# Splitting the expert scatter-accumulate into a main and a side DRAM table, with the side table folded into yacc on the Vector engine during the expert loop

A Trainium2 kernel in raw Bass, reviewed for correctness before it was run.

## The reference

~~~python
import numpy as np
import jax
import jax.numpy as jnp
def _softmax(x, axis=-1):
    return jax.nn.softmax(x, axis=axis)
def _gelu(x):
    return jax.nn.gelu(x, approximate=True)
def _silu(x):
    return jax.nn.silu(x)
def _sigmoid(x):
    return jax.nn.sigmoid(x)
def _layernorm(x, axis=-1, eps=1e-05):
    m = jnp.mean(x, axis=axis, keepdims=True)
    v = jnp.var(x, axis=axis, keepdims=True)
    return (x - m) / jnp.sqrt(v + eps)
def _scatter_add(tgt, idx, src, axis=0):
    return tgt.at[idx].add(src)
def _segment_sum(src, seg, n):
    return jax.ops.segment_sum(src, seg, n)
kernel_name = 'mk_seq_postln_d1_jaxref_r8_bf8295'
def setup_inputs(seed: int=0):
    np.random.seed(seed)
    _w = jnp.asarray
    def _L0_attn_setup():
        import jax, jax.numpy as jnp
        import numpy as np
        B, T, D_MODEL = (2, 256, 256)
        N_HEADS, D_HEAD = (16, 128)
        MAX_SEQ_LEN = 256
        LOGIT_SOFTCAP = 50.0
        EPS = 1e-06
        def precompute_rope(dim, max_seq_len, theta=10000.0):
            freqs = 1.0 / theta ** (np.arange(0, dim, 2, dtype=np.float32) / dim)
            t = np.arange(max_seq_len, dtype=np.float32)
            angles = np.outer(t, freqs)
            return (jnp.asarray(np.cos(angles)), jnp.asarray(np.sin(angles)))
        def rmsnorm(x, w):
            return x * jax.lax.rsqrt(jnp.mean(x * x, axis=-1, keepdims=True) + EPS) * w
        def apply_rope(x, cos, sin):
            n = x.shape[1]
            x1, x2 = (x[..., ::2], x[..., 1::2])
            c = cos[:n][None, :, None, :]
            s = sin[:n][None, :, None, :]
            out = jnp.stack([x1 * c - x2 * s, x1 * s + x2 * c], axis=-1)
            return out.reshape(x.shape)
        key = jax.random.key(seed)
        ks = jax.random.split(key, 6)
        x = jax.random.normal(ks[0], (B, T, D_MODEL), dtype=jnp.float32)
        wq = 0.02 * jax.random.normal(ks[1], (N_HEADS * D_HEAD, D_MODEL), dtype=jnp.float32)
        wk = 0.02 * jax.random.normal(ks[2], (N_HEADS * D_HEAD, D_MODEL), dtype=jnp.float32)
        wv = 0.02 * jax.random.normal(ks[3], (N_HEADS * D_HEAD, D_MODEL), dtype=jnp.float32)
        wo = 0.02 * jax.random.normal(ks[4], (D_MODEL, N_HEADS * D_HEAD), dtype=jnp.float32)
        q_norm_w = jnp.ones((D_HEAD,), dtype=jnp.float32)
        k_norm_w = jnp.ones((D_HEAD,), dtype=jnp.float32)
        rope_cos, rope_sin = precompute_rope(D_HEAD, MAX_SEQ_LEN)
        return {'x': x, 'wq': wq, 'wk': wk, 'wv': wv, 'wo': wo, 'q_norm_w': q_norm_w, 'k_norm_w': k_norm_w, 'rope_cos': rope_cos, 'rope_sin': rope_sin}
    _L0_attn_in = _L0_attn_setup()
    def _L0_ffn_setup():
        import jax, jax.numpy as jnp
        import numpy as np
        B, S, H = (1, 128, 256)
        I = 176
        E = 32
        K = 6
        G = 8
        TG = 3
        NSH = 2
        SCALE = 16.0
        C = 48
        def _moe_forward(x3, gate_w, w_gate_up, w_down, ws_gate_up, ws_down):
            b, s, h = x3.shape
            x = x3.reshape(-1, h)
            T = x.shape[0]
            logits = x @ gate_w.T
            grouped = logits.reshape(T, G, E // G)
            group_scores = jnp.max(grouped, axis=-1)
            _, group_idx = jax.lax.top_k(group_scores, TG)
            group_keep = jnp.zeros((T, G), bool).at[jnp.arange(T)[:, None], group_idx].set(True)
            masked = jnp.where(group_keep[..., None], grouped, 0.0)
            scores = masked.reshape(T, E)
            probs = jax.nn.softmax(scores.astype(jnp.float32), axis=-1)
            topk_w, topk_idx = jax.lax.top_k(probs, K)
            topk_w = topk_w * SCALE
            flat_e = topk_idx.reshape(-1)
            tok_idx = jnp.repeat(jnp.arange(T), K)
            oh = jax.nn.one_hot(flat_e, E, dtype=jnp.int32)
            pos = jnp.take_along_axis(jnp.cumsum(oh, axis=0) - 1, flat_e[:, None], axis=1)[:, 0]
            valid = pos < C
            slot = jnp.where(valid, flat_e * C + pos, E * C)
            buf = jnp.zeros((E * C + 1, h), x.dtype).at[slot].set(x[tok_idx])
            xb = buf[:E * C].reshape(E, C, h)
            gu = jnp.einsum('ech,ehf->ecf', xb, w_gate_up)
            g, u = jnp.split(gu, 2, axis=-1)
            act = jax.nn.silu(g) * u
            yb = jnp.einsum('eci,eih->ech', act, w_down)
            yflat = jnp.concatenate([yb.reshape(E * C, h), jnp.zeros((1, h), yb.dtype)], axis=0)
            y_pairs = yflat[slot].reshape(T, K, h)
            out = jnp.einsum('tk,tkh->th', topk_w.astype(x.dtype), y_pairs)
            gu_s = x @ ws_gate_up
            gs, us = jnp.split(gu_s, 2, axis=-1)
            out = out + jax.nn.silu(gs) * us @ ws_down
            return out.reshape(b, s, h)
        key = jax.random.key(seed)
        ks = jax.random.split(key, 6)
        s = 0.02
        return {'hidden_states': jax.random.normal(ks[0], (B, S, H), jnp.float32), 'gate_w': jax.random.normal(ks[1], (E, H), jnp.float32) * s, 'w_gate_up': jax.random.normal(ks[2], (E, H, 2 * I), jnp.float32) * s, 'w_down': jax.random.normal(ks[3], (E, I, H), jnp.float32) * s, 'ws_gate_up': jax.random.normal(ks[4], (H, 2 * I * NSH), jnp.float32) * s, 'ws_down': jax.random.normal(ks[5], (I * NSH, H), jnp.float32) * s}
    _L0_ffn_in = _L0_ffn_setup()
    _d = {'L0_attn_x': _L0_attn_in['x'], 'L0_attn_wq': _L0_attn_in['wq'], 'L0_attn_wk': _L0_attn_in['wk'], 'L0_attn_wv': _L0_attn_in['wv'], 'L0_attn_wo': _L0_attn_in['wo'], 'L0_attn_q_norm_w': _L0_attn_in['q_norm_w'], 'L0_attn_k_norm_w': _L0_attn_in['k_norm_w'], 'L0_attn_rope_cos': _L0_attn_in['rope_cos'], 'L0_attn_rope_sin': _L0_attn_in['rope_sin'], 'L0_ffn_gate_w': _L0_ffn_in['gate_w'], 'L0_ffn_w_gate_up': _L0_ffn_in['w_gate_up'], 'L0_ffn_w_down': _L0_ffn_in['w_down'], 'L0_ffn_ws_gate_up': _L0_ffn_in['ws_gate_up'], 'L0_ffn_ws_down': _L0_ffn_in['ws_down']}
    _x0 = _d['L0_attn_x']
    _d['L0_attn_x'] = jax.random.normal(jax.random.fold_in(jax.random.key(seed), 1), (2, 1024, 256), dtype=_x0.dtype)
    del _x0
    return _d
def reference(L0_attn_x, L0_attn_wq, L0_attn_wk, L0_attn_wv, L0_attn_wo, L0_attn_q_norm_w, L0_attn_k_norm_w, L0_attn_rope_cos, L0_attn_rope_sin, L0_ffn_gate_w, L0_ffn_w_gate_up, L0_ffn_w_down, L0_ffn_ws_gate_up, L0_ffn_ws_down):
    def _L0_attn_ref(x, wq, wk, wv, wo, q_norm_w, k_norm_w, rope_cos, rope_sin):
        import jax, jax.numpy as jnp
        import numpy as np
        B, T, D_MODEL = (2, 256, 256)
        N_HEADS, D_HEAD = (16, 128)
        MAX_SEQ_LEN = 256
        LOGIT_SOFTCAP = 50.0
        EPS = 1e-06
        def precompute_rope(dim, max_seq_len, theta=10000.0):
            freqs = 1.0 / theta ** (np.arange(0, dim, 2, dtype=np.float32) / dim)
            t = np.arange(max_seq_len, dtype=np.float32)
            angles = np.outer(t, freqs)
            return (jnp.asarray(np.cos(angles)), jnp.asarray(np.sin(angles)))
        def rmsnorm(x, w):
            return x * jax.lax.rsqrt(jnp.mean(x * x, axis=-1, keepdims=True) + EPS) * w
        def apply_rope(x, cos, sin):
            n = x.shape[1]
            x1, x2 = (x[..., ::2], x[..., 1::2])
            c = cos[:n][None, :, None, :]
            s = sin[:n][None, :, None, :]
            out = jnp.stack([x1 * c - x2 * s, x1 * s + x2 * c], axis=-1)
            return out.reshape(x.shape)
        Bx, Tx, _ = x.shape
        scale = D_HEAD ** (-0.5)
        q = (x @ wq.T).reshape(Bx, Tx, N_HEADS, D_HEAD).transpose(0, 2, 1, 3)
        k = (x @ wk.T).reshape(Bx, Tx, N_HEADS, D_HEAD).transpose(0, 2, 1, 3)
        v = (x @ wv.T).reshape(Bx, Tx, N_HEADS, D_HEAD).transpose(0, 2, 1, 3)
        q = rmsnorm(q, q_norm_w)
        k = rmsnorm(k, k_norm_w)
        q = apply_rope(q, rope_cos, rope_sin)
        k = apply_rope(k, rope_cos, rope_sin)
        scores = jnp.einsum('bhtd,bhsd->bhts', q, k) * scale
        scores = LOGIT_SOFTCAP * jnp.tanh(scores / LOGIT_SOFTCAP)
        mask = jnp.triu(jnp.ones((Tx, Tx), dtype=bool), k=1)
        scores = jnp.where(mask[None, None], -jnp.inf, scores)
        attn = jax.nn.softmax(scores, axis=-1)
        out = jnp.einsum('bhts,bhsd->bhtd', attn, v)
        out = out.transpose(0, 2, 1, 3).reshape(Bx, Tx, N_HEADS * D_HEAD)
        return out @ wo.T
    def _L0_ffn_ref(hidden_states, gate_w, w_gate_up, w_down, ws_gate_up, ws_down):
        import jax, jax.numpy as jnp
        import numpy as np
        B, S, H = (1, 128, 256)
        I = 176
        E = 32
        K = 6
        G = 8
        TG = 3
        NSH = 2
        SCALE = 16.0
        C = 48
        def _moe_forward(x3, gate_w, w_gate_up, w_down, ws_gate_up, ws_down):
            b, s, h = x3.shape
            x = x3.reshape(-1, h)
            T = x.shape[0]
            logits = x @ gate_w.T
            grouped = logits.reshape(T, G, E // G)
            group_scores = jnp.max(grouped, axis=-1)
            _, group_idx = jax.lax.top_k(group_scores, TG)
            group_keep = jnp.zeros((T, G), bool).at[jnp.arange(T)[:, None], group_idx].set(True)
            masked = jnp.where(group_keep[..., None], grouped, 0.0)
            scores = masked.reshape(T, E)
            probs = jax.nn.softmax(scores.astype(jnp.float32), axis=-1)
            topk_w, topk_idx = jax.lax.top_k(probs, K)
            topk_w = topk_w * SCALE
            flat_e = topk_idx.reshape(-1)
            tok_idx = jnp.repeat(jnp.arange(T), K)
            oh = jax.nn.one_hot(flat_e, E, dtype=jnp.int32)
            pos = jnp.take_along_axis(jnp.cumsum(oh, axis=0) - 1, flat_e[:, None], axis=1)[:, 0]
            valid = pos < C
            slot = jnp.where(valid, flat_e * C + pos, E * C)
            buf = jnp.zeros((E * C + 1, h), x.dtype).at[slot].set(x[tok_idx])
            xb = buf[:E * C].reshape(E, C, h)
            gu = jnp.einsum('ech,ehf->ecf', xb, w_gate_up)
            g, u = jnp.split(gu, 2, axis=-1)
            act = jax.nn.silu(g) * u
            yb = jnp.einsum('eci,eih->ech', act, w_down)
            yflat = jnp.concatenate([yb.reshape(E * C, h), jnp.zeros((1, h), yb.dtype)], axis=0)
            y_pairs = yflat[slot].reshape(T, K, h)
            out = jnp.einsum('tk,tkh->th', topk_w.astype(x.dtype), y_pairs)
            gu_s = x @ ws_gate_up
            gs, us = jnp.split(gu_s, 2, axis=-1)
            out = out + jax.nn.silu(gs) * us @ ws_down
            return out.reshape(b, s, h)
        return _moe_forward(hidden_states, gate_w, w_gate_up, w_down, ws_gate_up, ws_down)
    x = L0_attn_x
    x = _layernorm(x + _L0_attn_ref(x, L0_attn_wq, L0_attn_wk, L0_attn_wv, L0_attn_wo, L0_attn_q_norm_w, L0_attn_k_norm_w, L0_attn_rope_cos, L0_attn_rope_sin), axis=-1)
    x = _layernorm(x + _L0_ffn_ref(x, L0_ffn_gate_w, L0_ffn_w_gate_up, L0_ffn_w_down, L0_ffn_ws_gate_up, L0_ffn_ws_down), axis=-1)
    return x
_drawn_inputs = setup_inputs
def setup_inputs(seed=0):
    import zlib
    import numpy as np
    out = dict(_drawn_inputs(seed))
    spreads = {'L0_attn_q_norm_w': (1.0, 0.6), 'L0_attn_k_norm_w': (1.0, 0.6)}
    factors = {'L0_attn_rope_cos': 3.655,
     'L0_attn_rope_sin': 3.084,
     'L0_ffn_gate_w': 3.182,
     'L0_ffn_ws_gate_up': 2.844,
     'L0_ffn_ws_down': 2.852}
    for name, (base, spread) in spreads.items():
        noise = np.random.default_rng([zlib.crc32(name.encode()), seed]).standard_normal(out[name].shape)
        drawn = base * np.exp(spread * noise) if base else spread * noise
        out[name] = jnp.asarray(drawn.astype(out[name].dtype))
    for name, factor in factors.items():
        out[name] = (out[name] * factor).astype(out[name].dtype)
    return out
~~~

## The kernel before

This version passed the check below.

Parts that the change does not touch are left out, as marked.

~~~python
import numpy as np
import concourse.bass as bass
from concourse import mybir
from concourse.alu_op_type import AluOpType as ALU
from contextlib import ExitStack
F32 = mybir.dt.float32
F32R = mybir.dt.float32r
BF16 = mybir.dt.bfloat16
I32 = mybir.dt.int32
ACT = mybir.ActivationFunctionType
AX = mybir.AxisListType.X
P = 128
BLK = P // 32
B, T, D = 2, 1024, 256
H, DH = 16, 128
N = B * T
NT = N // P
TT = T // P
KC = D // P
CAP = 50.0
RMS_EPS, LN_EPS = 1e-6, 1e-5
E, G, TOPG, TOPK, C = 32, 8, 3, 6, 48
EG = E // G
FI = 176
FH = FI // 2
SI = 2 * FI
SFC = [(0, 128), (128, 128), (256, 96)]
ROUTE_SCALE = 16.0
LANE = 64
PAIRS = E // 2
WR = 8
XD = D + E
ACCR = N + P
ROUNDS = C // 8
NEG = -3.0e38
POS = 3.0e38
SR = 2
RING = TT
COLS = [T - P * j for j in range(TT)]
AT = [sum(COLS[:j]) for j in range(TT)]
# ... lines 41 to 43 left out
PJ = 6
UNIT_ORDER = "q0 q1 k0 k1 ss sums op0 op1 v0 op2 op3 v1".split()
BEHIND = {"sums", "op0", "op1", "op2", "op3"}
PROLOGUE = "q0 q1 k0 k1 v0 v1 ss".split()
def units(b, old=True, new=True):
    return [(b, k) for k in UNIT_ORDER if (old if k in BEHIND else new)]
UNITS_FIRST = units(0, old=False) + units(1)
UNITS_HEAD = units(0) + units(1)
UNITS_LAST = units(0) + units(1, new=False)
UNITS_TAIL = units(0, new=False)
BASE1 = len(PROLOGUE) + len(UNITS_FIRST)
BASE_TAIL = BASE1 + (H - 2) * len(UNITS_HEAD) + len(UNITS_LAST)
UNITS_ALL = BASE_TAIL + len(UNITS_TAIL)
class Head:
    def __init__(self, h, kind):
        self.h = h
        self.first, self.last = kind == "first", kind == "last"
        self.units = {"first": UNITS_FIRST, "middle": UNITS_HEAD, "last": UNITS_LAST, "tail": UNITS_TAIL}[kind]
        self.base = {"first": len(PROLOGUE), "tail": BASE_TAIL}.get(kind, (h - 1) * len(UNITS_HEAD) + BASE1)
        self.parity = {"first": len(PROLOGUE), "tail": BASE_TAIL}.get(kind, BASE1) % 2
    def unit(self, b, k):
        n = self.units.index((b, k))
        return self.base + n + 1, PJ + (self.parity + n) % 2
CONSTS = 4
PADS = 12
SHARED_UNITS = N // 512 * len(SFC)
SHARED_FIRST = 5
SHARED_SECOND = 7
SHARED_THIRD = 8
SHARED_FOURTH = 11
FILL_UP = {0: 11}
FILL_DOWN = {p: p - 1 for p in range(1, 13)}
ADDED = len(FILL_DOWN)
SLOT_TURNS = {2: 2, 5: 3}
SUM_BANKS = [0, 1, 4, 5, 6, 7, 2, 3]
def block_kernel(nc, x, xT_d, wqkv_d, wo_d, qn, kn, cos_d, sin_d, gw_d, wgu_d, wd_d, wsgu_d, wsd_d, out):
    rq_d = nc.dram_tensor("rq_rows", (B, T), F32, kind="Internal").ap()
    x1_d = nc.dram_tensor("x1_rows", (ACCR, XD), F32, kind="Internal").ap()
    acc_d = nc.dram_tensor("acc_rows", (2 * ACCR, D), F32, kind="Internal").ap()
    ctx = ExitStack()
    with ctx:
        def sb(name, shape, dt=F32):
            return ctx.enter_context(nc.sbuf_tensor(name, shape, dt))
        def sem(name):
            return ctx.enter_context(nc.semaphore(name))
        yacc = sb("yacc", [P, NT, D])
        ones = sb("ones", [P, 32])
        mhalf = sb("mhalf", [P, 2 * TT])
        ident = sb("ident", [P, P])
        stats = sb("stats", [P, NT, 6])
        mv = sb("mv", [P, NT, 2])
        lnv = sb("lnv", [P, NT])
        lnr = sb("lnr", [P, NT])
        att = ExitStack()
        def asb(name, shape, dt=F32):
            return att.enter_context(nc.sbuf_tensor(name, shape, dt))
# ... lines 100 to 158 left out
        def rsb(name, shape, dt=F32):
            return route.enter_context(nc.sbuf_tensor(name, shape, dt))
# ... lines 161 to 175 left out
        x1T = shared.enter_context(nc.sbuf_tensor("x1T", [P, KC, N], F32))
        actS = shared.enter_context(nc.sbuf_tensor("actS", [P, 3, N], F32))
# ... lines 178 to 180 left out
        ps = ctx.enter_context(nc.psum_tensor("ps", [P, 8, 512], F32))
# ... lines 182 to 202 left out
        moe_in, x1_out = sem("moe_in"), sem("x1_out")
        x1t_done, x1t_read, pads = sem("x1t_done"), sem("x1t_read"), sem("pads")
        logit_done = sem("logit_done")
        diff_done, e_done, sel_done = sem("diff_done"), sem("e_done"), sem("sel_done")
        zeros_set, zeros_out = sem("zeros_set"), sem("zeros_out")
        wts_done, wts_out = sem("wts_done"), sem("wts_out")
        selt_done, firsts_done, merge_done = sem("selt_done"), sem("firsts_done"), sem("merge_done")
        lists_done, slot_done, place_done = sem("lists_done"), sem("slot_done"), sem("place_done")
        gu_done, gu_read, act_done = sem("gu_done"), sem("gu_read"), sem("act_done")
        sd_done, sd_read, sd_added = sem("sd_done"), sem("sd_read"), sem("sd_added")
        xg_in = [sem(f"xg_in{q}") for q in range(4)]
        xbt_done, xbt_read = sem("xbt_done"), sem("xbt_read")
        ew_in = [sem(f"ew_in{k}") for k in range(WR)]
        egu_done, esil_done, eact_done = sem("egu_done"), sem("esil_done"), sem("eact_done")
        et_done, et_read = sem("et_done"), sem("et_read")
        ey_done, ey_evac, added = sem("ey_done"), sem("ey_evac"), sem("added")
        acc_in = [sem(f"acc_in{k}") for k in range(NT // 2)]
        sum_done, var2, rln2, nmr_done, norm_done, out_done = sem("sum_done"), sem("var2"), sem("rln2"), sem("nmr_done"), sem("norm_done"), sem("out_done")
        def sum_place(i):
            return ps[:, SUM_BANKS[i // 2], D * (i % 2):D * (i % 2) + D]
        def shared_bank(n):
            return 4 + 2 * (n % 2) if n < SHARED_FOURTH else 2
        block = ctx.enter_context(nc.Block())
        x_v = x.rearrange("(i p) d -> p i d", p=P)
        x1_v = x1_d[0:N, :].rearrange("(i p) d -> p i d", p=P)
        accA_v = acc_d[0:N, :].rearrange("(i p) d -> p i d", p=P)
        accB_v = acc_d[ACCR:ACCR + N, :].rearrange("(i p) d -> p i d", p=P)
        out_v = out.rearrange("(i p) d -> p i d", p=P)
        wgu_v = wgu_d.rearrange("e (c p) f -> p e c f", p=P)
        wd_v = wd_d.rearrange("e (c p) n -> p e c n", p=FH)
        @block.sync
        def _(sp):
            sp.dma_start(wraw[:, :, :, :], wqkv_d[0, :, 0:2]).then_inc(w_in, 16)
            sp.dma_start(xraw[:, 0, 0:T], xT_d[0:P, 0:T]).then_inc(xT_in[0], 16)
            sp.dma_start(wv[:, :, :], wqkv_d[0, :, 2]).then_inc(wv_in, 16)
            for c in range(KC):
                sp.dma_start(xraw[:, c, T:N], xT_d[P * c:P * c + P, T:N]).then_inc(xT_in[1], 16)
            sp.dma_start(woraw[:, :], wo_d[0]).then_inc(wo_in, 16)
            sp.dma_start(yacc[:, :, :], x_v).then_inc(x_in, 16)
            def rq_broadcast(step, b):
                sp.wait_ge(rqT_done, step + 1)
                row = rq_d[b].rearrange("(j g r) -> j g r", g=BLK, r=32)
                for g in range(BLK):
                    sp.dma_start(row[:, g, :], rqT[32 * g:32 * g + TT, :]).then_inc(rq_out, 16)
                sp.wait_ge(rq_out, step * 64 + 64)
                sp.dma_start(rqB[:, :], rq_d[b:b + 1, :].to_broadcast([P, T])).then_inc(rqB_in, 16)
            sp.wait_ge(zeros_set, 1)
            zero = pacc[:, :]
            rows = acc_d.rearrange("(p r) d -> p (r d)", p=P)
            for c0 in range(0, 2 * ACCR // P * D, T):
                cn = min(T, 2 * ACCR // P * D - c0)
                sp.dma_start(rows[:, c0:c0 + cn], zero[:, 0:cn]).then_inc(zeros_out, 16)
            sp.dma_start(x1_d[N:ACCR, :], zero[:, 0:XD]).then_inc(zeros_out, 16)
            rq_broadcast(0, 0)
            with sp.Fori(0, H - 1) as h:
                sp.wait_ge(wlo_done, h + 1)
                sp.dma_start(wraw[:, :, :, :], wqkv_d[bass.ds(h + 1, 1), :, 0:2].rearrange("o p m c d -> p (o m) c d")).then_inc(w_in, 16)
                rq_broadcast(h * B + 1, 1)
                sp.wait_ge(wv_free, h + 1)
                sp.dma_start(wv[:, :, :], wqkv_d[bass.ds(h + 1, 1), :, 2].rearrange("o p c d -> p (o c) d")).then_inc(wv_in, 16)
                sp.wait_ge(wolo_done, h + 1)
                sp.dma_start(woraw[:, :], wo_d[bass.ds(h + 1, 1)].rearrange("o p n -> p (o n)")).then_inc(wo_in, 16)
                rq_broadcast(h * B + 2, 0)
            rq_broadcast(H * B - 1, 1)
            sp.wait_ge(pj_free, UNITS_ALL)
            sp.dma_start(gwT[:, :, :], gw_d.rearrange("(c p) e -> p c e", p=P)).then_inc(moe_in, 16)
            sp.dma_start(wsgu[:, :, :], wsgu_d.rearrange("(c p) f -> p c f", p=P)).then_inc(moe_in, 16)
            for c, (f0, fn) in enumerate(SFC):
                sp.dma_start(wsd[0:fn, c, :], wsd_d[f0:f0 + fn, :]).then_inc(moe_in, 16)
            def expert_weights(p):
                sp.dma_start(wgu[:, p % WR], wgu_v[:, 2 * p:2 * p + 2]).then_inc(ew_in[p % WR], 16)
                sp.dma_start(wd[:, p % WR], wd_v[:, 2 * p:2 * p + 2]).then_inc(ew_in[p % WR], 16)
            for p in range(WR):
                if p in (1, 3):
                    b = p // 2
                    sp.wait_ge(x1_done, b + 1)
                    sp.dma_start(x1_v[:, TT * b:TT * b + TT, 0:D], yacc[:, TT * b:TT * b + TT, :]).then_inc(x1_out, 16)
                expert_weights(p)
            sp.wait_ge(wts_done, 1)
            sp.dma_start(x1_v[:, :, D:XD], wts[:, :, :]).then_inc(wts_out, 16)
            for p in range(WR, PAIRS):
                sp.wait_ge(ey_done, p - WR + 1)
                expert_weights(p)
            sp.wait_ge(added, 16 * PAIRS)
            sp.wait_ge(sd_done, NT)
            for k in range(NT // 2):
                sp.dma_start(accA[:, 2 * k:2 * k + 2, :], accA_v[:, 2 * k:2 * k + 2, :]).then_inc(acc_in[k], 16)
                sp.dma_start(accB[:, 2 * k:2 * k + 2, :], accB_v[:, 2 * k:2 * k + 2, :]).then_inc(acc_in[k], 16)
            for k in range(NT // 2):
                sp.wait_ge(norm_done, k + 1)
                sp.dma_start(out_v[:, 2 * k:2 * k + 2, :], accA[:, 2 * k:2 * k + 2, :]).then_inc(out_done, 16)
            sp.wait_ge(out_done, 16 * (NT // 2))
        @block.tensor
        def _(pe):
            mm = nc.tensor.matmul
            pe.sem_inc(pv_done, RING)
            def mm3(out_, left, right, start, stop):
                mm(out_, left[0], right[0], start=start, stop=False)
                mm(out_, left[0], right[1], start=False, stop=False)
# ... lines 302 to 304 left out
            ALL = slice(None)
            def open_unit(count):
                if not isinstance(count, int) or count > 2:
                    pe.wait_ge(pj_free, count - 2)
            def project(what, b, count, bank_no):
# ... lines 310 to 321 left out
                last.then_inc(pj_done, 1)
            def strip_sums(bank_no, c0, by_strip):
                for g in range(BLK):
                    last = mm(ps[32 * g:32 * g + 32, bank_no, c0:c0 + 32 * TT].rearrange("p (j r) -> p j r", r=32), ones[:, :],
                              by_strip[:, g], start=True, stop=True, tile_position=(0, 32 * g))
                return last
            def strips(row):
                return row.rearrange("p (j g r) -> p g j r", g=BLK, r=32)
            def sums_of_squares(step, count, bank_no):
# ... lines 331 to 335 left out
            def scores(s, b, j):
                pe.wait_ge(tanh_done, s * TT + (1 if j == 0 else j))
                buf = ps[:, 2 * (j % 2):2 * (j % 2) + 2, :].rearrange("p k n -> p (k n)")
                for t0, t1 in ([(P * j, 512), (512, T)] if j < 4 else [(P * j, T)]):
# ... lines 340 to 437 left out
            def shared_up(n):
                tc, (f0, fn) = n // 3, SFC[n % 3]
                if n >= 2:
                    pe.wait_ge(gu_read, n - 1 if n < SHARED_FOURTH else n)
                for u in range(2):
                    for k in range(KC):
# ... lines 444 to 469 left out
            def shared_down(i):
                if i % 4 == 0:
                    pe.wait_ge(act_done, 3 * (i // 4) + 3)
                if i == 0:
                    pe.wait_ge(gu_read, SHARED_UNITS)
                if 2 <= i < ADDED:
                    pe.wait_ge(sd_added, i - 1)
                place_ = ps[:, 2 + i % 2, 0:D] if i < ADDED else sum_place(i)
                for c, (f0, fn) in enumerate(SFC):
                    last = mm(place_, actS[0:fn, c, P * i:P * i + P], wsd[0:fn, c, :], start=c == 0 and i < ADDED, stop=c == 2 and i < ADDED)
                last.then_inc(sd_done, 1)
            def add_rows(k, rows, start, stop):
                return mm(ps[:, SUM_BANKS[k], :], ident[:, :], rows[:, 2 * k:2 * k + 2, :].rearrange("p i d -> p (i d)"), start=start, stop=stop)
            for n in range(1, SHARED_FIRST):
# ... lines 484 to 502 left out
            def slots_turned(n):
# ... lines 504 to 506 left out
                if n >= 2:
                    pe.wait_ge(xbt_read, n - 1 if n < 2 * KC else n)
                for r in range(4):
                    last = nc.tensor.transpose(ps[:, n % 2 if n < 2 * KC else 1, P * r:P * r + P], xg[:, 4 * q + r, P * c:P * c + P], ident[:, :])
                last.then_inc(xbt_done, 1)
            def gate_up(p):
                pe.wait_ge(ew_in[p % WR], 32 * (p // WR) + 32)
                pe.wait_ge(xbt_read, KC * (p // 4) + KC)
                if p == 0:
                    pe.wait_ge(gu_read, SHARED_FOURTH)
                if p >= 2:
                    pe.wait_ge(eact_done, p - 1)
# ... lines 519 to 533 left out
            def expert_down(p):
                pe.wait_ge(et_read, p + 1)
                if p >= 2:
                    pe.wait_ge(ey_evac, p - 1)
                for f in range(2):
                    for u in range(2):
                        last = mm(ps[LANE * u:LANE * u + LANE, 6 + p % 2, 0:D], actT[:, p % 2, f, LANE * u:LANE * u + LANE],
                                  wd[:, p % WR, u, f, :], start=f == 0, stop=f == 1, tile_position=(0, LANE * u))
                last.then_inc(ey_done, 1)
            for n in range(2 * KC):
                slots_turned(n)
            gate_up(0)
            for p in range(PAIRS):
                if p + 1 < PAIRS:
                    gate_up(p + 1)
                turn_act(p)
                if p in FILL_UP:
                    shared_up(FILL_UP[p])
                if p in FILL_DOWN:
                    shared_down(FILL_DOWN[p])
                expert_down(p)
                if p in SLOT_TURNS:
                    for c in range(KC):
                        slots_turned(SLOT_TURNS[p] * KC + c)
            pe.wait_ge(sd_added, ADDED)
            for k in range(ADDED // 2, NT // 2):
                add_rows(k, yacc, True, False)
            for i in range(ADDED, NT):
                shared_down(i)
            pe.wait_ge(et_read, PAIRS)
            pe.wait_ge(xbt_read, KC * 4)
            for k in range(ADDED // 2):
                if SUM_BANKS[k] == 6:
                    pe.wait_ge(ey_evac, PAIRS)
                add_rows(k, yacc, True, False)
            for k in range(NT // 2):
                pe.wait_ge(acc_in[k], 32)
                add_rows(k, accA, False, False)
                add_rows(k, accB, False, True).then_inc(sum_done, 1)
        @block.scalar
        def _(act):
            act.sem_inc(tanh_done, 1)
            act.dma_start(xraw[:, 1, 0:T], xT_d[P:D, 0:T]).then_inc(xT_in[0], 16)
            for dst_, src_ in ((gtmp[:, 0, :], cos_d), (gtmp[:, 1, :], sin_d), (nrm[:, 0, :], qn), (nrm[:, 1, :], kn)):
                act.dma_start(dst_, src_).then_inc(small_in, 16)
            def copy_hi(dst, src):
                return nc.scalar.activation(dst, src, ACT.Copy)
            for b in range(B):
                act.wait_ge(xT_in[b], 16 * KC)
                copy_hi(xT[0][:, :, b * T:b * T + T], xraw[:, :, b * T:b * T + T]).then_inc(xhi_done, 1)
            def squares_free(step):
                if not (isinstance(step, int) and step == 0):
                    act.wait_ge(folded, step)
            def projected(what, b, step, count, bank_no):
                act.wait_ge(pj_done, count)
                bank = ps[:, bank_no, :]
                cols = slice(512 * int(what[1]), 512 * int(what[1]) + 512)
                if what[0] == "q":
                    if not (isinstance(step, int) and step == 0):
                        act.wait_ge(qf_done, step)
                    nc.scalar.activation(qsq[:, cols], bank, ACT.Square).then_inc(qsq_done, 1)
                    return
                if what[0] == "k":
                    squares_free(step)
                    nc.scalar.activation(ksq[:, cols], bank, ACT.Square).then_inc(ksq_done, 1)
                copy_hi((kT if what[0] == "k" else vS)[0][:, b, cols], bank).then_inc(kvhi_done, 1)
            for n, what in enumerate(PROLOGUE):
                if what != "ss":
                    projected(what, 0, 0, n + 1, PJ + n % 2)
            def tanh(s, b, j):
                t = s * TT + j
                act.wait_ge(s_ready, t + 1)
                if j == 0:
                    act.wait_ge(rk_done, s + 1)
                if j:
                    act.wait_ge(pacc_done, t + 1)
                elif not (isinstance(s, int) and s == 0):
                    act.wait_ge(pacc_done, t + 2 - TT)
                act.wait_ge(plo_done, t + 1)
                buf = ps[:, 2 * (j % 2):2 * (j % 2) + 2, :].rearrange("p k n -> p (k n)")
                nc.scalar.activation(praw[:, raw_at(b, j)], buf[:, P * j:T], ACT.Tanh,
                                     scale=rk[:, b, j:j + 1]).then_inc(tanh_done, 1)
            def exp(s, b, j):
                act.wait_ge(tanh_done, s * TT + j + 2)
                tile = praw[:, raw_at(b, j)]
                nc.scalar.activation(tile, tile, ACT.Exp, scale=CAP).then_inc(exp_done, 1)
            def hi(s, b, j):
                act.wait_ge(mask_done, s * TT + j + 1)
                act.wait_ge(pv_done, s * TT + j + 1)
                copy_hi(prob[0][:, AT[j]:AT[j] + COLS[j]], praw[:, raw_at(b, j)]).then_inc(phi_done, 1)
            def output_hi(s):
                act.wait_ge(pv_done, s * TT + TT + RING)
                copy_hi(oT[0][:, :], ps[:, 4:6, :].rearrange("p k n -> p (k n)")).then_inc(ohi_done, 1)
            def step(hd, b, old=True, new=True):
# ... lines 628 to 676 left out
            output_hi(s - 1)
            act.wait_ge(pj_free, UNITS_ALL)
            for n in range(2 * NT // 4):
                act.wait_ge(x1t_done, n + 1)
                nc.scalar.activation(x1T[:, n % KC, 512 * (n // KC):512 * (n // KC) + 512], ps[:, n % 2, :], ACT.Copy).then_inc(x1t_read, 1)
            def shared_halves(n):
                fn = SFC[n % 3][1]
                act.wait_ge(gu_done, n + 1)
                if n >= SR:
                    act.wait_ge(act_done, n - SR + 1)
                nc.scalar.activation(silu_s[0:fn, n % SR, :], ps[0:fn, shared_bank(n), :], ACT.Silu)
                nc.scalar.activation(up_s[0:fn, n % SR, :], ps[0:fn, shared_bank(n) + 1, :], ACT.Copy).then_inc(gu_read, 1)
            for n in range(2):
                shared_halves(n)
            act.wait_ge(diff_done, 1)
            nc.scalar.activation(wts[:, :, :], wts[:, :, :], ACT.Exp).then_inc(e_done, 1)
            for n in range(2, SHARED_FOURTH):
                shared_halves(n)
            def expert_silu(p):
                act.wait_ge(egu_done, p + 1)
                if p >= 2:
                    act.wait_ge(eact_done, p - 1)
                nc.scalar.activation(silE[:, p % 2, :], ps[:, 4 + p % 2, 0:FI], ACT.Silu).then_inc(esil_done, 1)
            def expert_out(p):
                act.wait_ge(ey_done, p + 1)
                if p >= 4:
                    act.wait_ge(added, 16 * (p - 3))
                for u in range(2):
                    rows = slice(LANE * u, LANE * u + LANE)
                    ins = nc.scalar.activation(ye[rows, p % 4, :], ps[rows, 6 + p % 2, 0:D], ACT.Copy,
                                               scale=xg[rows, p, D + 2 * p + u:D + 2 * p + u + 1])
                ins.then_inc(ey_evac, 1)
            expert_silu(0)
            for p in range(PAIRS):
                if p + 1 < PAIRS:
                    expert_silu(p + 1)
                if p in FILL_UP:
                    shared_halves(FILL_UP[p])
                expert_out(p)
            for k in range(NT // 2):
                act.wait_ge(nmr_done, k + 1)
                for i in (2 * k, 2 * k + 1):
                    last = nc.scalar.activation(accA[:, i, :], sum_place(i), ACT.Identity, bias=nmr[:, i:i + 1], scale=lnr[:, i:i + 1])
                last.then_inc(norm_done, 1)
        @block.gpsimd
        def _(pool):
            nc.gpsimd.memset(ones[:, :], 1.0).then_inc(consts, 1)
            nc.gpsimd.memset(mhalf[:, :], -0.5).then_inc(consts, 1)
            nc.gpsimd.memset(ident[:, :], 0.0).then_inc(consts, 1)
            nc.gpsimd.memset(pacc[:, :], 0.0).then_inc(zeros_set, 1)
            pool.wait_ge(consts, 3)
            nc.gpsimd.affine_select(out=ident[:, :], in_=ident[:, :], compare_op=ALU.not_equal, fill=1.0, base=0,
                                    pattern=[[1, P]], channel_multiplier=-1).then_inc(consts, 1)
            pool.wait_ge(consts, CONSTS)
            nc.gpsimd.memset(rq[:, :], 0.0).then_inc(rq_set, 1)
            pool.wait_ge(g_done, 5)
            pool.wait_ge(rq_set, 1)
            def rms_queries(b, count):
                pool.wait_ge(pj_free, count)
                nc.gpsimd.tensor_tensor(rq[:, 0:TT], var[:, b, 0:TT], mhalf[:, 0:TT], ALU.pow).then_inc(rq_done, 1)
            def rms_keys(b):
                nc.gpsimd.tensor_tensor(rk[:, b, :], var[:, b, TT:2 * TT], mhalf[:, TT:2 * TT], ALU.pow).then_inc(rk_done, 1)
            pool.sem_inc(pacc_done, RING)
            nc.gpsimd.tensor_copy(gcur[:, :], ghead[:, 0:1]).then_inc(gcur_done, 1)
            rms_queries(0, PROLOGUE.index("ss") + 1)
            rms_keys(0)
# ... lines 743 to 749 left out
            def accumulate(s, b, j):
# ... lines 751 to 755 left out
                if j == 0:
                    pool.sem_inc(waited, 1)
                    nc.gpsimd.tensor_copy(pacc[:, 0:P], raw[:, 0:P]).then_inc(pacc_done, 1)
                else:
                    before = praw[:, raw_at(b, 0)][:, P:T] if j == 1 else pacc[:, P * j:T]
                    pool.wait_ge(pacc_done, t + RING)
                    nc.gpsimd.tensor_tensor(pacc[:, P * j:T], before, raw, ALU.add).then_inc(pacc_done, 1)
            def next_head_weight(h, s):
                pool.wait_ge(qf_done, s + 1)
                pool.sem_inc(waited, 1)
                nc.gpsimd.tensor_copy(gcur[:, :], ghead[:, bass.ds(h + 1, 1)]).then_inc(gcur_done, 1)
            def step(hd, b, old=True, new=True):
                h, s = hd.h, hd.h * B + b
# ... lines 769 to 772 left out
                        accumulate(s - 1, 1 - b, j)
                if new:
                    if b == 1:
                        next_head_weight(h, s)
                mask(s, b, 0)
                mask(s, b, 1)
                if new:
                    rms_queries(1 - b, hd.unit(b, "ss")[0])
                mask(s, b, 2)
                mask(s, b, 3)
                if new:
                    rms_keys(1 - b)
                mask(s, b, 4)
                mask(s, b, 5)
            first, last = Head(0, "first"), Head(H - 1, "last")
            pool.wait_ge(zeros_out, 16 * ((2 * ACCR // P * D + T - 1) // T + 1))
            step(first, 0, old=False)
            step(first, 1)
            with pool.Fori(1, H - 1) as h:
                for b in range(B):
                    step(Head(h, "middle"), b)
            step(last, 0)
            step(last, 1, new=False)
            for j in (6, 7):
                mask(B * H - 1, 1, j)
            for j in range(TT):
                accumulate(B * H - 1, 1, j)
            def layernorm_rstd(b):
                pool.wait_ge(var1, b + 1)
                nc.gpsimd.tensor_tensor(lnr[:, TT * b:TT * b + TT], lnv[:, TT * b:TT * b + TT], mhalf[:, 0:TT], ALU.pow).then_inc(rln1, 1)
            layernorm_rstd(0)
            pool.wait_ge(pj_free, UNITS_ALL)
            nc.gpsimd.memset(grp[:, :, G:G + 5], NEG).then_inc(pads, 1)
            nc.gpsimd.memset(mk[:, :, E:E + 2], NEG).then_inc(pads, 1)
            layernorm_rstd(1)
            pool.wait_ge(rln1, 2)
# ... lines 809 to 812 left out
            pool.wait_ge(pads, 6)
            nc.gpsimd.iota(spare[:, :], pattern=[[0, 1]], base=0, channel_multiplier=1,
                           allow_small_or_imprecise_dtypes=True).then_inc(pads, 1)
            for u in range(2):
                pool.wait_ge(pads, 7 + u)
                nc.gpsimd.memset(base[LANE * u:LANE * u + LANE, :], float(N + u * ACCR)).then_inc(pads, 1)
            pool.wait_ge(pads, 9)
            nc.gpsimd.memset(lists[:, :, :], 0.0).then_inc(pads, 1)
            nc.gpsimd.memset(lane[:, :, :], 0.0).then_inc(pads, 1)
            pool.wait_ge(pads, 11)
            nc.gpsimd.affine_select(out=lane[:, :, :], in_=lane[:, :, :], compare_op=ALU.not_equal, fill=1.0, base=0,
                                    pattern=[[-1, 2], [-2, PAIRS]], channel_multiplier=1).then_inc(pads, 1)
            pool.wait_ge(pads, PADS)
            def shared_product(n):
                c, fn, tc = n % 3, SFC[n % 3][1], n // 3
                pool.wait_ge(gu_read, n + 1)
                nc.gpsimd.tensor_tensor(actS[0:fn, c, 512 * tc:512 * tc + 512], silu_s[0:fn, n % SR, :], up_s[0:fn, n % SR, :],
                                        ALU.mult).then_inc(act_done, 1)
            def gather(p):
                nc.gpsimd.indirect_dma_start(xg[:, p, :], None, x1_d, bass.IndirectOffsetOnAxis(ap=toki[:, p:p + 1], axis=0)).then_inc(xg_in[p // 4], 16)
            def scatter(p):
                pool.wait_ge(ey_evac, p + 1)
                if p:
                    pool.wait_ge(added, 16 * p)
                nc.gpsimd.indirect_dma_start(acc_d, bass.IndirectOffsetOnAxis(ap=acci[:, p:p + 1], axis=0), ye[:, p % 4, :], None,
                                             compute_op=ALU.add).then_inc(added, 16)
            for n in range(SHARED_THIRD):
                shared_product(n)
            pool.wait_ge(place_done, 2)
            pool.wait_ge(x1_out, 16 * B)
            pool.wait_ge(wts_out, 16)
            for p in range(4):
                gather(p)
            for n in range(SHARED_THIRD, SHARED_FOURTH - 1):
                shared_product(n)
            for p in range(4, 8):
                gather(p)
            shared_product(SHARED_FOURTH - 1)
            for p in range(8, 12):
                gather(p)
            for p in range(PAIRS):
                if p in FILL_UP:
                    shared_product(FILL_UP[p])
                scatter(p)
                if p == 1:
                    for g in range(12, PAIRS):
                        gather(g)
            for k in range(NT // 2):
                pool.wait_ge(var2, k + 1)
                nc.gpsimd.tensor_tensor(lnr[:, 2 * k:2 * k + 2], lnv[:, 2 * k:2 * k + 2], mhalf[:, 0:2], ALU.pow).then_inc(rln2, 1)
        @block.vector
        def _(dve):
# ... lines 865 to 869 left out
            ALL = slice(None)
# ... lines 871 to 885 left out
            dve.wait_ge(g_done, 3)
            v.tensor_tensor(gtmp[:, 2, :], gtmp[:, 2, :], gtmp[:, 3, :], ALU.add).then_inc(g_done, 1)
            dve.wait_ge(g_done, 4)
            v.tensor_scalar(ghead[:, :], gtmp[:, 2, :], nrm[:, 2, :], DH ** -0.5 / CAP, ALU.mult, ALU.mult).then_inc(g_done, 1)
# ... lines 890 to 892 left out
            def projected(what, b, step, count, bank_no):
                dve.wait_ge(pj_done, count)
                bank = ps[:, bank_no, :]
                if what == "ss":
# ... lines 897 to 900 left out
                    v.tensor_scalar(var[:, b, :], sqT[:, :].rearrange("p (n r) -> p n r", r=32)[:, :, 0],
                                    1.0 / DH, RMS_EPS, ALU.mult, ALU.add).then_inc(pj_free, 1)
                    return
                cols = slice(512 * int(what[1]), 512 * int(what[1]) + 512)
                if what[0] == "q":
# ... lines 906 to 909 left out
                    return
                dve.wait_ge(kvhi_done, step * 4 + ["k0", "k1", "v0", "v1"].index(what) + 1)
                dst = kT if what[0] == "k" else vS
                lo_of(dst[1][:, b, cols], bank, dst[0][:, b, cols], pj_free)
# ... lines 914 to 1024 left out
            def layernorm_stats(b):
# ... lines 1026 to 1028 left out
                settle()
                v.tensor_scalar(lnv[:, TT * b:TT * b + TT], mv[:, TT * b:TT * b + TT, 1], LN_EPS, None, ALU.add).then_inc(var1, 1)
            def normalise(i):
                return v.tensor_scalar(yacc[:, i, :], yacc[:, i, :], mv[:, i, 0:1], lnr[:, i:i + 1], ALU.subtract, ALU.mult)
# ... lines 1033 to 1111 left out
            settle()
            counted(v.scalar_tensor_tensor(place[:, :], slot, -1.0, empty[:, :], ALU.mult, ALU.add))
            settle()
            v.tensor_scalar(toki[:, :], place[:, :], float(N), None, ALU.add).then_inc(place_done, 1)
            v.tensor_scalar(acci[:, :], place[:, :], base[:, :], None, ALU.add).then_inc(place_done, 1)
            def slots_turned(n):
                q, c = n // KC, n % KC
                dve.wait_ge(xbt_done, n + 1)
                v.tensor_copy(xbT[:, c, 512 * q:512 * q + 512], ps[:, n % 2 if n < 2 * KC else 1, :]).then_inc(xbt_read, 1)
            def product(p):
                dve.wait_ge(esil_done, p + 1)
                if p >= 2:
                    dve.wait_ge(et_done, p - 1)
                v.tensor_tensor(actE[:, p % 2, :], silE[:, p % 2, :], ps[:, 4 + p % 2, FI:2 * FI], ALU.mult).then_inc(eact_done, 1)
            def turned(p):
                dve.wait_ge(et_done, p + 1)
                if p >= 2:
                    dve.wait_ge(ey_done, p - 1)
                v.tensor_copy(actT[:, p % 2].rearrange("f k s -> f (k s)"), ps[0:FH, 0, 0:2 * P]).then_inc(et_read, 1)
            def add_shared(i):
                dve.wait_ge(sd_done, i + 1)
                v.tensor_tensor(yacc[:, i, :], yacc[:, i, :], ps[:, 2 + i % 2, 0:D], ALU.add).then_inc(sd_added, 1)
            for n in range(2 * KC):
                slots_turned(n)
            dve.wait_ge(x1_out, 16 * B)
            product(0)
            for p in range(PAIRS):
                turned(p)
                if p + 1 < PAIRS:
                    product(p + 1)
                if p in FILL_DOWN:
                    add_shared(FILL_DOWN[p])
                if p in SLOT_TURNS:
                    for c in range(KC):
                        slots_turned(SLOT_TURNS[p] * KC + c)
            for k in range(NT // 2 + 1):
                two = slice(2 * k, 2 * k + 2)
                if k < NT // 2:
                    dve.wait_ge(sum_done, k + 1)
                    for i in range(2 * k, 2 * k + 2):
                        counted(v.bn_stats(stats[:, i, :], sum_place(i)))
                    settle()
                    for i in range(2 * k, 2 * k + 2):
                        counted(v.bn_aggr(mv[:, i, :], stats[:, i, :]))
                    settle()
                    v.tensor_scalar(lnv[:, two], mv[:, two, 1], LN_EPS, None, ALU.add).then_inc(var2, 1)
                if k:
                    was = slice(2 * k - 2, 2 * k)
                    dve.wait_ge(rln2, k)
                    v.scalar_tensor_tensor(nmr[:, was], mv[:, was, 0], -1.0, lnr[:, was], ALU.mult, ALU.mult).then_inc(nmr_done, 1)
def kernel(**inputs):
# ... lines 1163 to 1181 left out
    for name, arr in arrays.items():
        arr = np.ascontiguousarray(arr)
        feed[f"in_{name}"] = arr
        args.append(nc.dram_tensor(f"in_{name}", arr.shape, mybir.dt.from_np(arr.dtype), kind="ExternalInput").ap())
    args.append(nc.dram_tensor("out_0", (N, D), F32, kind="ExternalOutput").ap())
# ... lines 1187 to 1190 left out
~~~

## The change

The scatter-adds of the sixteen expert pairs used to form one serial chain on `acc_d`. The change sends pairs 1, 3, 5 and 7 to a second zeroed table, `acc2_d`, with its own semaphore, so that neighbouring early scatters can overlap. Once the four side scatters have landed, SP loads the side table through `accA` in eight quarter-size pieces. The Vector engine adds those pieces into `yacc` in the late expert trips, before TensorE sums `yacc` with the main table.

~~~diff
--- before.py
+++ after.py
@@ -74,13 +74,17 @@
 FILL_UP = {0: 11}
 FILL_DOWN = {p: p - 1 for p in range(1, 13)}
 ADDED = len(FILL_DOWN)
 SLOT_TURNS = {2: 2, 5: 3}
+SIDE = [p for p in range(WR) if p % 2]
+MAIN = [p for p in range(PAIRS) if p not in SIDE]
+SIDE_ADDS = {11: (0, 1), 12: (2, 3), 14: (4, 5), 15: (6, 7)}
 SUM_BANKS = [0, 1, 4, 5, 6, 7, 2, 3]
 def block_kernel(nc, x, xT_d, wqkv_d, wo_d, qn, kn, cos_d, sin_d, gw_d, wgu_d, wd_d, wsgu_d, wsd_d, out):
     rq_d = nc.dram_tensor("rq_rows", (B, T), F32, kind="Internal").ap()
     x1_d = nc.dram_tensor("x1_rows", (ACCR, XD), F32, kind="Internal").ap()
     acc_d = nc.dram_tensor("acc_rows", (2 * ACCR, D), F32, kind="Internal").ap()
+    acc2_d = nc.dram_tensor("acc2_rows", (2 * ACCR, D), F32, kind="Internal").ap()
     ctx = ExitStack()
     with ctx:
         def sb(name, shape, dt=F32):
             return ctx.enter_context(nc.sbuf_tensor(name, shape, dt))
@@ -214,11 +218,17 @@
         xbt_done, xbt_read = sem("xbt_done"), sem("xbt_read")
         ew_in = [sem(f"ew_in{k}") for k in range(WR)]
         egu_done, esil_done, eact_done = sem("egu_done"), sem("esil_done"), sem("eact_done")
         et_done, et_read = sem("et_done"), sem("et_read")
-        ey_done, ey_evac, added = sem("ey_done"), sem("ey_evac"), sem("added")
+        ey_done, ey_evac, added, side_added = sem("ey_done"), sem("ey_evac"), sem("added"), sem("side_added")
+        side_in, side_done = [sem(f"side_in{n}") for n in range(8)], sem("side_done")
         acc_in = [sem(f"acc_in{k}") for k in range(NT // 2)]
         sum_done, var2, rln2, nmr_done, norm_done, out_done = sem("sum_done"), sem("var2"), sem("rln2"), sem("nmr_done"), sem("norm_done"), sem("out_done")
+        def written(engine, p):
+            if p in SIDE:
+                engine.wait_ge(side_added, 16 * (SIDE.index(p) + 1))
+            else:
+                engine.wait_ge(added, 16 * (MAIN.index(p) + 1))
         def sum_place(i):
             return ps[:, SUM_BANKS[i // 2], D * (i % 2):D * (i % 2) + D]
         def shared_bank(n):
             return 4 + 2 * (n % 2) if n < SHARED_FOURTH else 2
@@ -226,8 +236,9 @@
         x_v = x.rearrange("(i p) d -> p i d", p=P)
         x1_v = x1_d[0:N, :].rearrange("(i p) d -> p i d", p=P)
         accA_v = acc_d[0:N, :].rearrange("(i p) d -> p i d", p=P)
         accB_v = acc_d[ACCR:ACCR + N, :].rearrange("(i p) d -> p i d", p=P)
+        side_v = [acc2_d[ACCR * u:ACCR * u + N, :].rearrange("(i p) d -> p i d", p=P) for u in range(2)]
         out_v = out.rearrange("(i p) d -> p i d", p=P)
         wgu_v = wgu_d.rearrange("e (c p) f -> p e c f", p=P)
         wd_v = wd_d.rearrange("e (c p) n -> p e c n", p=FH)
         @block.sync
@@ -247,12 +258,13 @@
                 sp.wait_ge(rq_out, step * 64 + 64)
                 sp.dma_start(rqB[:, :], rq_d[b:b + 1, :].to_broadcast([P, T])).then_inc(rqB_in, 16)
             sp.wait_ge(zeros_set, 1)
             zero = pacc[:, :]
-            rows = acc_d.rearrange("(p r) d -> p (r d)", p=P)
-            for c0 in range(0, 2 * ACCR // P * D, T):
-                cn = min(T, 2 * ACCR // P * D - c0)
-                sp.dma_start(rows[:, c0:c0 + cn], zero[:, 0:cn]).then_inc(zeros_out, 16)
+            for table in (acc_d, acc2_d):
+                rows = table.rearrange("(p r) d -> p (r d)", p=P)
+                for c0 in range(0, 2 * ACCR // P * D, T):
+                    cn = min(T, 2 * ACCR // P * D - c0)
+                    sp.dma_start(rows[:, c0:c0 + cn], zero[:, 0:cn]).then_inc(zeros_out, 16)
             sp.dma_start(x1_d[N:ACCR, :], zero[:, 0:XD]).then_inc(zeros_out, 16)
             rq_broadcast(0, 0)
             with sp.Fori(0, H - 1) as h:
                 sp.wait_ge(wlo_done, h + 1)
@@ -282,9 +294,17 @@
             sp.dma_start(x1_v[:, :, D:XD], wts[:, :, :]).then_inc(wts_out, 16)
             for p in range(WR, PAIRS):
                 sp.wait_ge(ey_done, p - WR + 1)
                 expert_weights(p)
-            sp.wait_ge(added, 16 * PAIRS)
+            sp.wait_ge(side_added, 16 * len(SIDE))
+            sp.wait_ge(gu_read, SHARED_UNITS)
+            for n in range(8):
+                if n >= 4:
+                    sp.wait_ge(side_done, n - 3)
+                four = slice(4 * (n % 4), 4 * (n % 4) + 4)
+                sp.dma_start(accA[:, four, :], side_v[n // 4][:, four, :]).then_inc(side_in[n], 16)
+            sp.wait_ge(side_done, 8)
+            sp.wait_ge(added, 16 * len(MAIN))
             sp.wait_ge(sd_done, NT)
             for k in range(NT // 2):
                 sp.dma_start(accA[:, 2 * k:2 * k + 2, :], accA_v[:, 2 * k:2 * k + 2, :]).then_inc(acc_in[k], 16)
                 sp.dma_start(accB[:, 2 * k:2 * k + 2, :], accB_v[:, 2 * k:2 * k + 2, :]).then_inc(acc_in[k], 16)
@@ -555,8 +575,9 @@
                 if p in SLOT_TURNS:
                     for c in range(KC):
                         slots_turned(SLOT_TURNS[p] * KC + c)
             pe.wait_ge(sd_added, ADDED)
+            pe.wait_ge(side_done, 8)
             for k in range(ADDED // 2, NT // 2):
                 add_rows(k, yacc, True, False)
             for i in range(ADDED, NT):
                 shared_down(i)
@@ -699,9 +720,9 @@
                 nc.scalar.activation(silE[:, p % 2, :], ps[:, 4 + p % 2, 0:FI], ACT.Silu).then_inc(esil_done, 1)
             def expert_out(p):
                 act.wait_ge(ey_done, p + 1)
                 if p >= 4:
-                    act.wait_ge(added, 16 * (p - 3))
+                    written(act, p - 4)
                 for u in range(2):
                     rows = slice(LANE * u, LANE * u + LANE)
                     ins = nc.scalar.activation(ye[rows, p % 4, :], ps[rows, 6 + p % 2, 0:D], ACT.Copy,
                                                scale=xg[rows, p, D + 2 * p + u:D + 2 * p + u + 1])
@@ -784,9 +805,9 @@
                     rms_keys(1 - b)
                 mask(s, b, 4)
                 mask(s, b, 5)
             first, last = Head(0, "first"), Head(H - 1, "last")
-            pool.wait_ge(zeros_out, 16 * ((2 * ACCR // P * D + T - 1) // T + 1))
+            pool.wait_ge(zeros_out, 16 * (2 * ((2 * ACCR // P * D + T - 1) // T) + 1))
             step(first, 0, old=False)
             step(first, 1)
             with pool.Fori(1, H - 1) as h:
                 for b in range(B):
@@ -831,12 +852,17 @@
             def gather(p):
                 nc.gpsimd.indirect_dma_start(xg[:, p, :], None, x1_d, bass.IndirectOffsetOnAxis(ap=toki[:, p:p + 1], axis=0)).then_inc(xg_in[p // 4], 16)
             def scatter(p):
                 pool.wait_ge(ey_evac, p + 1)
-                if p:
-                    pool.wait_ge(added, 16 * p)
-                nc.gpsimd.indirect_dma_start(acc_d, bass.IndirectOffsetOnAxis(ap=acci[:, p:p + 1], axis=0), ye[:, p % 4, :], None,
-                                             compute_op=ALU.add).then_inc(added, 16)
+                row = bass.IndirectOffsetOnAxis(ap=acci[:, p:p + 1], axis=0)
+                if p in SIDE:
+                    if SIDE.index(p):
+                        pool.wait_ge(side_added, 16 * SIDE.index(p))
+                    nc.gpsimd.indirect_dma_start(acc2_d, row, ye[:, p % 4, :], None, compute_op=ALU.add).then_inc(side_added, 16)
+                else:
+                    if MAIN.index(p):
+                        pool.wait_ge(added, 16 * MAIN.index(p))
+                    nc.gpsimd.indirect_dma_start(acc_d, row, ye[:, p % 4, :], None, compute_op=ALU.add).then_inc(added, 16)
             for n in range(SHARED_THIRD):
                 shared_product(n)
             pool.wait_ge(place_done, 2)
             pool.wait_ge(x1_out, 16 * B)
@@ -1127,8 +1153,16 @@
                 dve.wait_ge(et_done, p + 1)
                 if p >= 2:
                     dve.wait_ge(ey_done, p - 1)
                 v.tensor_copy(actT[:, p % 2].rearrange("f k s -> f (k s)"), ps[0:FH, 0, 0:2 * P]).then_inc(et_read, 1)
+            def add_side(n):
+                dve.wait_ge(side_in[n], 16)
+                if n == 4:
+                    dve.wait_ge(sd_added, ADDED)
+                if n >= 4:
+                    dve.wait_ge(side_done, n - 3)
+                four = slice(4 * (n % 4), 4 * (n % 4) + 4)
+                v.tensor_tensor(yacc[:, four, :], yacc[:, four, :], accA[:, four, :], ALU.add).then_inc(side_done, 1)
             def add_shared(i):
                 dve.wait_ge(sd_done, i + 1)
                 v.tensor_tensor(yacc[:, i, :], yacc[:, i, :], ps[:, 2 + i % 2, 0:D], ALU.add).then_inc(sd_added, 1)
             for n in range(2 * KC):
@@ -1140,8 +1174,10 @@
                 if p + 1 < PAIRS:
                     product(p + 1)
                 if p in FILL_DOWN:
                     add_shared(FILL_DOWN[p])
+                for n in SIDE_ADDS.get(p, ()):
+                    add_side(n)
                 if p in SLOT_TURNS:
                     for c in range(KC):
                         slots_turned(SLOT_TURNS[p] * KC + c)
             for k in range(NT // 2 + 1):
~~~

## The check

The check is the build for the chip, then a run in the instruction-level simulator with its race detector on. The run must end, and the outputs must be finite and agree with the reference within bounds. The ways it can end:

A. it passes
B. a data race: two accesses to the same memory (SBUF, PSUM or DRAM) that nothing orders, a PSUM bank conflict among them
C. a semaphore race: a wait that different increments can meet, or an increment or clear that is not ordered with a wait and can change what the wait sees
D. deadlock or hang: instructions wait on each other for ever, whether the build finds the cycle, the simulator stops, or the run times out
E. NaN or inf turns up in an output or on the way
F. wrong values: finite, but they differ from the reference by more than the check allows
G. a read of memory that was never written or still holds another tile's data, or an access out of bounds
H. the build refuses the kernel: no space, an operand or instruction that the hardware rules do not allow, or a check of the builder such as low-precision accumulation
I. the chip stops the program with an error

## The review, before the run

**Scatter chains.** `SIDE` is [1, 3, 5, 7] and `MAIN` holds the other 12 pairs. Each scatter waits for the full count of its predecessor on its own table, so no two accumulating DMAs share a table or a semaphore in flight. `added` ends at 192 and `side_added` at 64, and SP's final waits match. Safe.

**ye reuse.** `expert_out(p)` calls `written(act, p - 4)`, which picks the right semaphore and count. For p=11 it waits for `side_added` 64. Safe.

**Zero fill.** Each table has 34·256 = 8704 columns, so nine DMAs. Two tables plus the `x1_d` rows make 19, and Pool waits for 16·(2·9+1). Scatters follow on Pool, so `acc2_d` is never read unwritten. Safe.

**accA as staging.** Its allocation is not shown. It is 16 KiB per partition, exactly the size of `x1T`. If it takes that place, `sp.wait_ge(gu_read, SHARED_UNITS)` (12) covers the last shared-up read. Pieces 4 to 7 wait `side_done` n-3, so the earlier add has read its quarter. The final load waits `side_done` 8. Safe on that assumption.

**Progress.** `add_side(0)` at trip 11 needs scatter 7, which needs nothing from DVE at trip 11 or later. SP has already issued all the expert weights, since those need only `ey_done` 8. Pieces 4 to 7 need `side_done` 1 to 4, given at trips 11 and 12. PE's `side_done` 8 wait comes after its loop. No cycle.

**yacc on the Vector engine.** This is the place that deserves the least trust. `add_shared(i)` updates `yacc[:, i]` at trip i+1, and `add_side(n)` updates four rows in place. The engine does not make its own read-after-write safe: the Trainium skill's "VectorE: DVE Perf Modes" says the drain between operations is no visibility fence and asks for a semaphore. The kernel follows that rule elsewhere, with `settle()` between `bn_stats` and `bn_aggr` and `dve.wait_ge(g_done, 4)` before `ghead`.

What DVE knows at each add comes from PE. `shared_down(i)` waits `sd_added` ≥ i-1, and `add_shared(i)` waits `sd_done` ≥ i+1.

- Trip 11: `add_shared(10)` has seen `shared_down(10)`, hence `sd_added` ≥ 9, so `add_shared` 0 to 8 are complete. `add_side(0)` touches rows 0–3 and `add_side(1)` rows 4–7. Ordered.
- Trip 12: `add_shared(11)` has seen `shared_down(11)`, hence `sd_added` ≥ 10, so 0 to 9 are complete. The next instruction is `add_side(2)`, which reads and writes rows 8–11. Rows 10 and 11 were written by `add_shared(10)` and by the immediately preceding `add_shared(11)`. Its only wait is `side_in[2]`, which SP raises after `side_added` and `gu_read`; neither depends on those two adds.
- Other waits at trip 12 do not help. `et_done` 13 traces back to `product(12)`, which DVE issues before `add_shared(10)`. `esil_done` 14 traces back to `turned(11)`, also before it.
- `add_side(3)` touches rows 12–15, which `add_shared` never writes. Ordered through `x1_out`.
- Trips 14 and 15: `side_done` n-3 orders each add after the earlier one on the same quarter.

The guard `if n == 4: dve.wait_ge(sd_added, ADDED)` comes two adds too late. The piece that needs it is n == 2, where all twelve increments have been issued and the wait could be met. Rows 10 and 11 are therefore an unordered read-after-write and write-after-write.

**Shapes and numerics.** `side_v` matches the `accA_v` layout, and both SBUF inputs start at partition 0. Only the order of the fp32 sum changes. Ten more semaphores and one DRAM tensor look affordable.

Chances: A 17%, B 72%, C 2%, D 3%, E 1%, F 2%, G 1%, H 2%, I 0%.

Forecast: B.

## The result

The version failed with a data race.

~~~text
RaceCondition: Single-core race (core 0)
READ(yacc) without proper synchronization with prior op WRITE(yacc) which is DVE instruction #1262, but this READ is only synchronized with DVE instructions through #1261.
Prior Instruction I-4497 : DVE TensorTensor wait:S[sd_done]>=11 out=[dt.float32@yacc_set+2560:[[4096, 128], [1, 256]]] in=[dt.float32@yacc_set+2560:[[4096, 128], [1, 256]], dt.float32@ps_set+1024:[[4096, 128], [1, 256]]] op=AluOpType.add  update:S[sd_added]++1
Current Instruction I-4511 : DVE TensorTensor wait:S[side_in2]>=16 out=[dt.float32@yacc_set+2048:[[4096, 128], [1, 1024]]] in=[dt.float32@yacc_set+2048:[[4096, 128], [1, 1024]], dt.float32@accA_set+2048:[[4096, 128], [1, 1024]]] op=AluOpType.add  update:S[side_done]++1
~~~

## The repair

A later version passed the same check. Against the failing version:

~~~diff
--- before.py
+++ after.py
@@ -1148,41 +1148,40 @@
                 dve.wait_ge(esil_done, p + 1)
                 if p >= 2:
                     dve.wait_ge(et_done, p - 1)
                 v.tensor_tensor(actE[:, p % 2, :], silE[:, p % 2, :], ps[:, 4 + p % 2, FI:2 * FI], ALU.mult).then_inc(eact_done, 1)
             def turned(p):
                 dve.wait_ge(et_done, p + 1)
                 if p >= 2:
                     dve.wait_ge(ey_done, p - 1)
                 v.tensor_copy(actT[:, p % 2].rearrange("f k s -> f (k s)"), ps[0:FH, 0, 0:2 * P]).then_inc(et_read, 1)
-            def add_side(n):
+            def add_side(n, shared):
                 dve.wait_ge(side_in[n], 16)
-                if n == 4:
-                    dve.wait_ge(sd_added, ADDED)
+                dve.wait_ge(sd_added, shared)
                 if n >= 4:
                     dve.wait_ge(side_done, n - 3)
                 four = slice(4 * (n % 4), 4 * (n % 4) + 4)
                 v.tensor_tensor(yacc[:, four, :], yacc[:, four, :], accA[:, four, :], ALU.add).then_inc(side_done, 1)
             def add_shared(i):
                 dve.wait_ge(sd_done, i + 1)
                 v.tensor_tensor(yacc[:, i, :], yacc[:, i, :], ps[:, 2 + i % 2, 0:D], ALU.add).then_inc(sd_added, 1)
             for n in range(2 * KC):
                 slots_turned(n)
             dve.wait_ge(x1_out, 16 * B)
             product(0)
             for p in range(PAIRS):
                 turned(p)
                 if p + 1 < PAIRS:
                     product(p + 1)
                 if p in FILL_DOWN:
                     add_shared(FILL_DOWN[p])
                 for n in SIDE_ADDS.get(p, ()):
-                    add_side(n)
+                    add_side(n, min(p, ADDED))
                 if p in SLOT_TURNS:
                     for c in range(KC):
                         slots_turned(SLOT_TURNS[p] * KC + c)
             for k in range(NT // 2 + 1):
                 two = slice(2 * k, 2 * k + 2)
                 if k < NT // 2:
                     dve.wait_ge(sum_done, k + 1)
                     for i in range(2 * k, 2 * k + 2):
                         counted(v.bn_stats(stats[:, i, :], sum_place(i)))
~~~

## Why

**The fault.** `add_shared(i)` updates `yacc[:, i, :]` in place. `add_side(n)` updates four rows at once, `four = slice(4 * (n % 4), 4 * (n % 4) + 4)`, also in place. Both run on the Vector engine, where program order alone does not show that one has finished before the other reads; the race detector asks for a semaphore wait here. For n below 4 the sole wait in `add_side` is `dve.wait_ge(side_in[n], 16)`.

**Reading the message.** The prior instruction waits for `sd_done` ≥ 11 and writes at offset 2560. Since 2560 / 256 = 10, it is `add_shared(10)`. `FILL_DOWN = {p: p - 1 for p in range(1, 13)}` places it in trip 11. The current instruction waits for `side_in2` and covers 1024 elements from offset 2048. That is rows 8 to 11, so it is `add_side(2)`, which `SIDE_ADDS` places in trip 12.

**What orders them.** From `add_shared(10)` onward the engine issues `add_side(0)`, `add_side(1)`, `turned(12)`, `product(13)`, `add_shared(11)` and `add_side(2)`. None of the waits on the way reports that `add_shared(10)` has finished:

- `add_shared(11)` waits for `shared_down(11)`. That waited only for `sd_added` ≥ i-1 = 10, which covers `add_shared` 0 to 9.
- `turned(12)` waits for `et_done` 13. Its chain reaches back to `product(12)`, issued just before `add_shared(10)`.
- `side_in[2]` is raised by an SP load that waited on `side_added` and `gu_read`, and neither depends on those adds.

This agrees with the tool's "only synchronized with DVE instructions through #1261", one instruction short of #1262. `add_shared(11)` is issued later still, so row 11 was equally uncovered.

The guard that should have ordered this, `if n == 4: dve.wait_ge(sd_added, ADDED)`, is attached to the fifth piece in trip 14. Rows 10 and 11 are first touched by the third piece in trip 12.

**The repair.** `add_side(n, min(p, ADDED))` and the unconditional `dve.wait_ge(sd_added, shared)` remove the race. When the side adds of trip p are reached, `add_shared` 0 to min(p, ADDED)-1 have been issued, so the wait asks for exactly the increments already issued: 11 in trip 11, then 12 in trips 12, 14 and 15. It is always reachable, because no later instruction has to supply an increment. It waits on the writer's own completion, so it is a cure and does not merely silence the check.

In trip 11 the wait of 11 is stricter than rows 0 to 7 need. No race was reported for `add_side(0)` or `add_side(1)`, which run before the reported instruction. Dropping the `n == 4` guard takes nothing away, since trip 14 still waits for 12.

A smaller change would move the old guard to `n == 2`; not run.

**Not settled.** The code of `turn_act` is left out, so the `et_done` chain to `product(12)` is inferred from the waits shown and from #1261. The failing run stopped at the race, so it shows nothing about output values.

## On a chip

A same-engine read-after-write with no semaphore is a real hazard by the Trainium skill's "VectorE: DVE Perf Modes", which measured stale tails, so a stale row 11 could in principle drop a shared-expert contribution. That page also says one intervening Vector operation removed the effect: `add_shared(10)` has five behind it, and `add_side(2)` reads 768 elements per partition before it reaches row 11. Harm is therefore not guaranteed and perhaps unlikely; no chip run is shown.

## The review in hindsight

The review was right in cause, place and letter. The deciding step was to ask which `add_shared` completions the engine had learned of at each `add_side`, rather than which had been issued: "`add_shared(11)` has seen `shared_down(11)`, hence `sd_added` ≥ 10, so 0 to 9 are complete."

It then set that against rows 8–11 and found rows 10 and 11 uncovered. It closed the remaining routes through `et_done`, `esil_done` and `side_in[2]`, and its `et_done` limit at `product(12)` fits the tool's "through #1261". It also called both adds of trip 11 ordered, and the tool raised nothing on them before `add_side(2)`. It saw that the `n == 4` guard "comes two adds too late", and the repair strengthens that very wait. No real flaw shows.

## What to carry to other kernels

When a new in-place operation joins others on the same tensor and the same Vector engine, program order does not make its read safe; find the completion wait that covers the most recent writer of each row it touches. A back-pressure wait such as `sd_added` ≥ i-1 leaves the newest writers unproven, so work out its exact count at each trip. Where a guard hangs on one index, check that this index is the first to touch the rows being guarded.
